# A change to a kernel

A Trainium2 kernel in Tile. Each change is traced through the code before it is run; then its result is given, and at the end why.

## The inputs

From the reference program:

~~~python
kernel_name = 'mk_hybrid_d1_jaxref_r4_5c62de'
~~~

The reference program's inputs, by name, type and shape:

~~~text
L0_attn_a_x: float32 [4, 512, 512]
L0_attn_a_gamma: float32 [512]
L0_attn_a_beta: float32 [512]
L0_attn_a_W1: float32 [128, 512]
L0_attn_a_b1: float32 [128]
L0_attn_a_W2: float32 [64, 128]
L0_attn_a_b2: float32 [64]
L0_attn_a_W3: float32 [1, 64]
L0_attn_a_b3: float32 [1]
L0_attn_a_Wqkv: float32 [192, 512]
L0_attn_a_bqkv: float32 [192]
L0_attn_a_Wout: float32 [512, 64]
L0_attn_a_bout: float32 [512]
L0_attn_b_W_attn: float32 [512, 1536]
L0_attn_b_W_proj: float32 [512, 512]
L0_attn_b_lambda_q1: float32 [512]
L0_attn_b_lambda_k1: float32 [512]
L0_attn_b_lambda_q2: float32 [512]
L0_attn_b_lambda_k2: float32 [512]
L0_ffn_w_gate_up: float32 [4096, 512]
L0_ffn_w_down: float32 [512, 2048]
~~~

## The kernel

This version passes the check below.

~~~python
from contextlib import ExitStack
import numpy as np
import concourse.bass as bass
import concourse.tile as tile
from concourse import bass_isa, mybir
from concourse._compat import with_exitstack
from concourse.masks import make_identity
F32 = mybir.dt.float32
F16 = mybir.dt.float16
I32 = mybir.dt.int32
U32 = mybir.dt.uint32
AF = mybir.ActivationFunctionType
ALU = mybir.AluOpType
AX = mybir.AxisListType
PSUM = bass.MemoryType.PSUM
DRAM = bass.MemoryType.DRAM
RED = bass_isa.ReduceOp
B, S, D = 4, 512, 512
NT = S // 128
KK = D // 128
INTER = 2048
NC = INTER // 128
TOPK = 51
ROUNDS = (TOPK + 7) // 8
GROUPS = (13, 13, 13, 12)
EPS = 1e-5
SX = 2.0 ** 10
PK_G, PK_B, PK_B1, PK_B2, PK_W3, PK_B3, PK_M1, PK_M2, PK_N = 0, 4, 8, 9, 10, 11, 12, 13, 14
@with_exitstack
def hybrid_block(ctx: ExitStack, tc: tile.TileContext, I, out, stage=99):
    nc = tc.nc
    V, A, P, T, SP = nc.vector, nc.scalar, nc.gpsimd, nc.tensor, nc.sync
    cpool = ctx.enter_context(tc.tile_pool(name="const", bufs=1))
    big = ctx.enter_context(tc.tile_pool(name="big", bufs=6))
    sm = ctx.enter_context(tc.tile_pool(name="small", bufs=2))
    ps = ctx.enter_context(tc.tile_pool(name="ps", bufs=3, space=PSUM))
    dram = ctx.enter_context(tc.tile_pool(name="dram", bufs=1, space=DRAM))
    def const(name, shape, dt=F32):
        return cpool.tile(shape, dt, name=name, tag=name)
    def bigt(name, shape=(128, NT, D), dt=F32):
        return big.tile(list(shape), dt, name=name, tag="big")
    def zt(name):
        return ps.tile([128, 512], F32, name=name, tag="z", bufs=2)
    def acct(name):
        return ps.tile([128, 512], F32, name=name, tag="acc", bufs=4)
    def mm(o, l, r, st, sp):
        T.matmul(o, l, r, start=st, stop=sp)
    pairp = ctx.enter_context(tc.tile_pool(name="pair", bufs=3))
    wst = ctx.enter_context(tc.tile_pool(name="wst", bufs=3))
    fp = ctx.enter_context(tc.tile_pool(name="ffn", bufs=2))
    def wtmp(name):
        return pairp.tile([128, 512], F32, name=name, tag="pt", bufs=6)
    ident = const("ident", [128, 128])
    make_identity(nc, ident)
    half = const("half", [128, 8])
    P.memset(half, 0.5)
    nhalf = const("nhalf", [128, 8])
    P.memset(nhalf, -0.5)
    ebase = const("ebase", [128, 2])
    P.memset(ebase, float(np.float32(np.e)))
    ones = const("ones", [128, 32])
    P.memset(ones, 1.0)
    pk = const("pk", [128, PK_N])
    SP.dma_start(pk, I["pk"])
    w1t = const("w1t", [128, KK, 128])
    SP.dma_start(w1t, I["w1t"])
    wqkv = const("wqkv", [128, KK, 192])
    SP.dma_start(wqkv, I["wqkv"])
    bqkv = const("bqkv", [128, 192])
    SP.dma_start(bqkv, I["bqkv"].to_broadcast([128, 192]))
    wout = const("wout", [65, D])
    SP.dma_start(wout, I["wout"])
    w2t = const("w2t", [128, 64])
    SP.dma_start(w2t, I["w2t"])
    xa_d = [dram.tile([128, NT, D], F32, name=f"xa{b}", tag=f"xa{b}") for b in range(B)]
    kv_d = [dram.tile([S, 128], F32, name=f"kv{b}", tag=f"kv{b}") for b in range(B)]
    wf_d = [dram.tile([128, 2, 1536], F16, name=f"wf{c}", tag=f"wf{c}") for c in range(NC)]
    wx_d = [dram.tile([128, 2, 2, 512], F16, name=f"wx{c}", tag=f"wx{c}") for c in range(8)]
    pw = const("pw", [128, 5])
    ipw = const("ipw", [128, 5])
    sc = const("sc", [128, 16])
    s_gu, s_d, s_a, s_p, s_w = (sc[:, i : i + 1] for i in range(5))
    c_tanh, c_down, c_exp, c_proj, c_kv, w_up, w_dn = (sc[:, i : i + 1] for i in range(5, 12))
    w2s = const("w2s", [128, 2, 64], F16)
    def pow2(dst, src, n):
        P.partition_all_reduce(dst, src, 128, RED.max)
        P.tensor_tensor(dst, dst, half[:, 0:n], ALU.pow)
        V.tensor_scalar(dst, dst, 1e-18, None, ALU.max)
        V.tensor_scalar(dst.bitcast(I32), dst.bitcast(I32), 0x7F800000, None, ALU.bitwise_and)
    def prep_w2():
        j2 = sm.tile([128, 64], F32, name="j2", tag="j2", bufs=1)
        n1 = const("n1", [128, 1])
        A.activation(j2, w2t, AF.Square, accum_out=n1)
        pow2(pw[:, 4:5], n1, 1)
        V.reciprocal(ipw[:, 4:5], pw[:, 4:5])
        V.tensor_scalar(s_w, ipw[:, 4:5], 2.0 ** 12, None, ALU.mult)
        V.tensor_scalar(w_up, ipw[:, 4:5], 2.0 ** 26, None, ALU.mult)
        V.tensor_scalar(w_dn, pw[:, 4:5], 2.0 ** -26, None, ALU.mult)
        wn = sm.tile([128, 64], F32, name="w2n", tag="j2", bufs=1)
        V.tensor_scalar(wn, w2t, s_w, -1.0, ALU.mult, ALU.mult)
        V.tensor_copy(w2s[:, 0, :], wn)
        V.tensor_tensor(w2s[:, 1, :], wn, w2s[:, 0, :], ALU.subtract)
    def prep_scales():
        n2 = sm.tile([128, 68], F32, name="n2", tag="pa", bufs=1)
        loads = [I["wgu"][t * 128 : (t + 1) * 128] for t in range(32)]
        loads += [I["wdn"][t * 128 : (t + 1) * 128, q * 512 : (q + 1) * 512] for t in range(4) for q in range(4)]
        loads += [I["wat"][t * 128 : (t + 1) * 128] for t in range(12)]
        loads += [I["wpr"][t * 128 : (t + 1) * 128] for t in range(4)]
        for i, src in enumerate(loads):
            w = wtmp(f"wn{i}")
            SP.dma_start(w, src)
            A.activation(w, w, AF.Square, accum_out=n2[:, i : i + 1])
        V.tensor_reduce(n2[:, 64:68], n2[:, 32:48].rearrange("p (t q) -> p t q", q=4), AX.X, ALU.add)
        nm = const("nm", [128, 4])
        for k, (lo, hi) in enumerate(((0, 32), (64, 68), (48, 60), (60, 64))):
            V.tensor_reduce(nm[:, k : k + 1], n2[:, lo:hi], AX.X, ALU.max)
        pow2(pw[:, 0:4], nm, 4)
        V.reciprocal(ipw[:, 0:4], pw[:, 0:4])
        for k, e in enumerate((9, 12, 9, 12)):
            V.tensor_scalar(sc[:, k : k + 1], ipw[:, k : k + 1], 2.0 ** e, None, ALU.mult)
        p = [pw[:, i : i + 1] for i in range(4)]
        V.tensor_scalar(c_tanh, p[0], 2.0 ** -20, None, ALU.mult)
        V.tensor_scalar(c_down, p[0], p[0], 2.0 ** -16, ALU.mult, ALU.mult)
        V.tensor_scalar(c_down, c_down, p[1], None, ALU.mult)
        V.tensor_scalar(c_proj, p[2], p[3], 2.0 ** -21, ALU.mult, ALU.mult)
        V.tensor_scalar(c_proj, c_proj, 0.8, None, ALU.mult)
    def prep_lambda():
        dt_ = sm.tile([128, 2], F32, name="ldot", tag="ldot", bufs=1)
        for i in range(2):
            lv = [wtmp(f"lam{i}_{j}") for j in range(2)]
            for j in range(2):
                k = 2 * j + i
                SP.dma_start(lv[j], I["lam"][:, k * D : (k + 1) * D].to_broadcast([128, D]))
            V.tensor_tensor(lv[0], lv[0], lv[1], ALU.mult)
            V.tensor_reduce(dt_[:, i : i + 1], lv[0], AX.X, ALU.add)
        ev = sm.tile([128, 2], F32, name="lexp", tag="lexp", bufs=1)
        P.tensor_tensor(ev, ebase, dt_, ALU.pow)
        lm = sm.tile([128, 4], F32, name="lmv", tag="lmv", bufs=1)
        lam, nlam, mx, ic = (lm[:, i : i + 1] for i in range(4))
        V.tensor_tensor(lam, ev[:, 0:1], ev[:, 1:2], ALU.subtract)
        V.tensor_scalar(lam, lam, 0.2, None, ALU.add)
        V.tensor_scalar(nlam, lam, -1.0, None, ALU.mult)
        V.tensor_tensor(mx, lam, nlam, ALU.max)
        V.tensor_scalar(mx, mx, 1.0, None, ALU.max)
        V.reciprocal(ic, mx)
        V.scalar_tensor_tensor(c_kv, pk[:, PK_M2 : PK_M2 + 1], nlam, pk[:, PK_M1 : PK_M1 + 1], ALU.mult, ALU.add)
        V.tensor_scalar(c_kv, c_kv, ic, 2.0 ** -15, ALU.mult, ALU.mult)
        V.tensor_scalar(c_exp, pw[:, 2:3], pw[:, 2:3], 2.0 ** -12, ALU.mult, ALU.mult)
        V.tensor_scalar(c_exp, c_exp, mx, None, ALU.mult)
    def wtile(name, n):
        return wst.tile([128, n], F16, name=name, tag="wst")
    def prep_split():
        jobs = [(I["wf"][c, :, q * 512 : (q + 1) * 512], wf_d[c][:, :, q * 512 : (q + 1) * 512], s_d if q == 2 else s_gu)
                for c in range(NC) for q in range(3)]
        jobs += [(I["wx"][:, c, :], wx_d[c // 2][:, :, c % 2, :], s_a if c < 12 else s_p) for c in range(16)]
        for i, (src, dst, s) in enumerate(jobs):
            w = wtmp(f"wr{i}")
            SP.dma_start(w, src)
            o = fp.tile([128, 2, 512], F16, name=f"ws{i}", tag="fh")
            A.activation(o[:, 0, :], w, AF.Copy, scale=s)
            V.scalar_tensor_tensor(o[:, 1, :], w, s, o[:, 0, :], ALU.mult, ALU.subtract)
            SP.dma_start(dst, o)
    def layernorm(name, src, dst, scale=1.0):
        st = sm.tile([128, NT, 6], F32, name=name + "st", tag="lnst")
        mv = sm.tile([128, NT, 2], F32, name=name + "mv", tag="lnmv")
        rs = sm.tile([128, 2, NT], F32, name=name + "rs", tag="lnrs")
        for t in range(NT):
            V.bn_stats(st[:, t, :], src[:, t, :])
        for t in range(NT):
            V.bn_aggr(mv[:, t, :], st[:, t, :])
        V.tensor_scalar(rs[:, 0, :], mv[:, :, 1], EPS, scale ** -2.0, ALU.add, ALU.mult)
        P.tensor_tensor(rs[:, 1, :], rs[:, 0, :], nhalf[:, 0:NT], ALU.pow)
        for t in range(NT):
            V.tensor_scalar(dst[:, t, :], src[:, t, :], mv[:, t, 0:1], rs[:, 1, t : t + 1], ALU.subtract, ALU.mult)
    st_a = {}
    def phase_a(b):
        x = bigt(f"x{b}")
        SP.dma_start(x, I["x"][b].rearrange("(t p) d -> p t d", p=128))
        xl = bigt(f"xl{b}")
        layernorm(f"ln0_{b}", x, xl)
        V.tensor_tensor(x, x, xl, ALU.add)
        SP.dma_start(xa_d[b], x)
        layernorm(f"ln1_{b}", xl, xl)
        xn = bigt(f"xnT{b}", (128, KK, S))
        for k in range(KK):
            tp = zt(f"xt{b}_{k}")
            for t in range(NT):
                T.transpose(tp[:, t * 128 : (t + 1) * 128], xl[:, t, k * 128 : (k + 1) * 128], ident)
            A.activation(xn[:, k, :], tp, AF.Identity, scale=pk[:, PK_G + k : PK_G + k + 1], bias=pk[:, PK_B + k : PK_B + k + 1])
        hp = zt(f"hp{b}")
        for k in range(KK):
            mm(hp, w1t[:, k, :], xn[:, k, :], k == 0, k == KK - 1)
        st = sm.tile([128, 6], F32, name=f"hst{b}", tag="hst")
        mv = sm.tile([128, 2], F32, name=f"hmv{b}", tag="hmv")
        V.bn_stats(st, hp[:, 0 : S // 2])
        V.bn_aggr(mv, st)
        ht = bigt(f"ht{b}", (128, 2, 2, S))
        hc, tr = ht[:, 0], ht[:, 1]
        V.tensor_scalar(hc[:, 0, :], hp, mv[:, 0:1], None, ALU.subtract)
        V.tensor_scalar(hc[:, 1, :], hc[:, 0, :], pk[:, PK_B1 : PK_B1 + 1], None, ALU.add)
        m1 = sm.tile([128, 6], F32, name=f"hm{b}", tag="hm")
        V.tensor_reduce(m1[:, 0:1], hc.rearrange("p a n -> p (a n)"), AX.X, ALU.max, apply_absolute_value=True)
        P.partition_all_reduce(m1[:, 1:2], m1[:, 0:1], 128, RED.max)
        V.tensor_scalar(m1[:, 1:2], m1[:, 1:2], 1e-18, None, ALU.max)
        V.tensor_scalar(m1[:, 1:2].bitcast(I32), m1[:, 1:2].bitcast(I32), 0x7F800000, None, ALU.bitwise_and)
        V.reciprocal(m1[:, 2:3], m1[:, 1:2])
        V.tensor_scalar(m1[:, 3:4], m1[:, 2:3], 2.0 ** 14, None, ALU.mult)
        V.tensor_scalar(m1[:, 4:5], m1[:, 2:3], w_up, pk[:, PK_B2 : PK_B2 + 1], ALU.mult, ALU.mult)
        V.tensor_scalar(m1[:, 5:6], m1[:, 1:2], w_dn, pk[:, PK_W3 : PK_W3 + 1], ALU.mult, ALU.mult)
        V.tensor_scalar(hc, hc, m1[:, 3:4], None, ALU.mult)
        V.tensor_scalar(tr.bitcast(I32), hc.bitcast(I32), -8192, None, ALU.bitwise_and)
        hw = pairp.tile([128, 2, S], F32, name=f"hw{b}", tag="hw", bufs=2)
        hv = hw.bitcast(F16).rearrange("p a (n t) -> p a n t", t=2)
        A.copy(hv[:, :, :, 1], tr)
        V.tensor_tensor(hv[:, :, :, 0], hc, tr, ALU.subtract)
        zp = zt(f"zp{b}")
        av = hw[:, 1, :].bitcast(F16).rearrange("p (g s k t) -> p g s k t", s=2, k=16, t=2)
        for n, (w, t) in enumerate(((0, 0), (1, 1), (0, 1))):
            for s in range(2):
                mm(zp[64 * s : 64 * s + 64, 0:256], w2s[:, w, :], av[:, :, s, :, t], n == 0, n == 2)
        zb = sm.tile([128, 256], F32, name=f"zb{b}", tag="zb")
        V.tensor_scalar(zb, zp[:, 0:256], -1.0, m1[:, 4:5], ALU.mult, ALU.add)
        w3 = sm.tile([128, 47], F32, name=f"w3{b}", tag="w3")
        P.memset(w3, 0.0)
        V.tensor_copy(w3[0:64, 15:16], m1[0:64, 5:6])
        V.tensor_copy(w3[64:128, 31:32], m1[64:128, 5:6])
        q = sm.tile([128, NT, 64], F32, name=f"q{b}", tag="q")
        kv = sm.tile([128, NT, 128], F32, name=f"kvs{b}", tag="kv", bufs=1)
        for t in range(NT):
            qp = zt(f"qp{b}_{t}")
            for k in range(KK):
                mm(qp[:, 0:192], xn[:, k, t * 128 : (t + 1) * 128], wqkv[:, k, :], k == 0, k == KK - 1)
            V.tensor_tensor(q[:, t, :], qp[:, 0:64], bqkv[:, 0:64], ALU.add)
            V.tensor_tensor(kv[:, t, :], qp[:, 64:192], bqkv[:, 64:192], ALU.add)
        SP.dma_start(kv_d[b].rearrange("(t p) e -> p t e", p=128), kv)
        st_a[b] = (hw, zb, w3, q)
    sims = {}
    def pair_tile(b, it):
        free = 4 * b + it < 6
        hw, zb, w3, _ = st_a[b]
        sim = ps.tile([128, S], F32, name=f"sim{b}_{it}", tag="sim", bufs=1)
        for k in range(16):
            rr = []
            for g in range(4):
                i1 = it * 128 + g * 32 + k
                m = pairp.tile([128, 2, S], F32, name=f"m{b}_{i1}", tag="m")
                V.tensor_scalar(m[:, 0, :], hw[:, 0, :], hw[:, 1, i1 : i1 + 1], None, ALU.min)
                V.tensor_scalar(m[:, 1, :], hw[:, 0, :], hw[:, 1, i1 + 16 : i1 + 17], None, ALU.min)
                mv = m.bitcast(F16).rearrange("p a (n t) -> p a n t", t=2)
                z = zt(f"z{b}_{i1}") if free and g % 3 else ps.tile([128, S], F32, name=f"z{b}_{i1}", tag="pz", bufs=1)
                for n, (w, t) in enumerate(((0, 0), (1, 1), (0, 1))):
                    for s in range(2):
                        mm(z[64 * s : 64 * s + 64, :], w2s[:, w, :], mv[:, s, :, t], n == 0, n == 2)
                r = pairp.tile([128, S], F32, name=f"r{b}_{i1}", tag="r", bufs=6)
                c = it * 64 + g * 16 + k
                A.activation(r, z, AF.Relu, bias=zb[:, c : c + 1])
                rr.append(r)
            for g in range(4):
                mm(sim[32 * g : 32 * g + 32, :], w3[:, 15 - k : 47 - k], rr[g], k == 0, k == 15)
        s = sm.tile([128, S], F32, name=f"sims{b}_{it}", tag="sims", bufs=2)
        A.activation(s, sim, AF.Identity, bias=pk[:, PK_B3 : PK_B3 + 1])
        dg = s[:, it * 128 : (it + 1) * 128]
        P.affine_select(dg, dg, [[-1, 128]], ALU.not_equal, 0.0, base=0, channel_multiplier=1)
        sims[b, it] = s
    gp = ctx.enter_context(tc.tile_pool(name="gath", bufs=5))
    aos = {}
    def topk_tile(b, it):
        s = sims.pop((b, it))
        idx = sm.tile([128, 8 * ROUNDS], U32, name=f"idx{b}_{it}", tag="idx")
        vm = sm.tile([128, 8 * ROUNDS], F32, name=f"vm{b}_{it}", tag="vm")
        for r in range(ROUNDS):
            sl = slice(8 * r, 8 * r + 8)
            V.max(vm[:, sl], s)
            V.max_index(idx[:, sl], vm[:, sl], s)
            if r + 1 < ROUNDS:
                V.match_replace(s, vm[:, sl], s, -3.0e38)
        q = st_a[b][3][:, it, :]
        sc_ = gp.tile([128, TOPK, 32], F32, name=f"sc{b}_{it}", tag="sc", bufs=1)
        gs = []
        lo = 0
        for gi, n in enumerate(GROUPS):
            g = gp.tile([128, 13, 128], F32, name=f"g{b}_{it}_{gi}", tag="g")
            for j in range(n):
                P.indirect_dma_start(
                    g[:, j, :], None, kv_d[b], bass.IndirectOffsetOnAxis(ap=idx[:, lo + j : lo + j + 1], axis=0))
            V.tensor_tensor(g[:, :n, 0:64], g[:, :n, 0:64], q.unsqueeze(1).to_broadcast([128, n, 64]), ALU.mult)
            V.tensor_tensor(sc_[:, lo : lo + n, :], g[:, :n, 0:32], g[:, :n, 32:64], ALU.add)
            gs.append((g, lo, n))
            lo += n
        mx = sm.tile([128, 2, 32], F32, name=f"mx{b}_{it}", tag="mx")
        V.tensor_reduce(mx[:, 0, :], sc_.rearrange("p n h -> p h n"), AX.X, ALU.max)
        V.tensor_tensor(sc_, sc_, mx[:, 0, :].unsqueeze(1).to_broadcast([128, TOPK, 32]), ALU.subtract)
        A.activation(sc_, sc_, AF.Exp, scale=float(1.0 / np.sqrt(2.0)))
        V.tensor_reduce(mx[:, 1, :], sc_.rearrange("p n h -> p h n"), AX.X, ALU.add)
        V.reciprocal(mx[:, 1, :], mx[:, 1, :])
        pa = sm.tile([128, 4, 64], F32, name=f"pa{b}_{it}", tag="pa", bufs=1)
        for gi, (g, lo, n) in enumerate(gs):
            pv = g[:, :n, 64:128]
            V.tensor_tensor(
                pv.rearrange("p n (d h) -> p n d h", d=2),
                pv.rearrange("p n (d h) -> p n d h", d=2),
                sc_[:, lo : lo + n, :].unsqueeze(2).to_broadcast([128, n, 2, 32]), ALU.mult)
            V.tensor_reduce(pa[:, gi, :], pv.rearrange("p n c -> p c n"), AX.X, ALU.add)
        ao = sm.tile([128, 64], F32, name=f"ao{b}_{it}", tag="ao", bufs=8)
        V.tensor_reduce(ao, pa.rearrange("p g c -> p c g"), AX.X, ALU.add)
        V.tensor_tensor(
            ao.rearrange("p (d h) -> p d h", d=2), ao.rearrange("p (d h) -> p d h", d=2),
            mx[:, 1, :].unsqueeze(1).to_broadcast([128, 2, 32]), ALU.mult)
        aos[b, it] = ao
    def out_a(b):
        X = big.tile([128, NT, D], F32, name=f"X{b}", tag="X", bufs=2)
        SP.dma_start(X, xa_d[b])
        for it in range(NT):
            tp = zt(f"aop{b}_{it}")
            T.transpose(tp[0:64, 0:128], aos.pop((b, it)), ident)
            at = sm.tile([65, 128], F32, name=f"at{b}_{it}", tag="at")
            P.memset(at[64:65, :], 1.0)
            A.copy(at[0:64, :], tp[0:64, 0:128])
            op = zt(f"op{b}_{it}")
            mm(op, at, wout, True, True)
            V.tensor_tensor(X[:, it, :], op, X[:, it, :], ALU.add)
        return X
    def normed_t(name, X):
        xh = bigt(name + "xh")
        layernorm(name, X, xh, scale=SX)
        xt = bigt(name + "xt", (128, 2, KK, S), F16)
        for t in range(NT):
            tp = zt(f"{name}t{t}")
            for k in range(KK):
                T.transpose(tp[:, k * 128 : (k + 1) * 128], xh[:, t, k * 128 : (k + 1) * 128], ident)
            tv = tp.rearrange("p (k n) -> p k n", k=KK)
            cs = slice(t * 128, (t + 1) * 128)
            A.copy(xt[:, 0, :, cs], tv)
            V.tensor_tensor(xt[:, 1, :, cs], tv, xt[:, 0, :, cs], ALU.subtract)
        return xt
    PARTS = ((0, 0), (0, 1), (1, 0))
    def ffn(name, X):
        xt = normed_t(name, X)
        acc = [acct(f"{name}a{t}") for t in range(NT)]
        for c in range(NC):
            w = wtile(f"{name}w{c}", 3072)
            SP.dma_start(w.rearrange("p (h n) -> p h n", h=2), wf_d[c])
            wg = w.rearrange("p (h n) -> p h n", h=2)[:, :, 0:1024].rearrange("p h (g k m) -> p h g k m", g=2, k=KK)
            wd = w.rearrange("p (h n) -> p h n", h=2)[:, :, 1024:1536]
            gu = []
            for g in range(2):
                z = zt(f"{name}z{c}_{g}")
                n = 0
                for (i, j) in PARTS:
                    for k in range(KK):
                        mm(z, wg[:, i, g, k, :], xt[:, j, k, :], n == 0, n == 11)
                        n += 1
                gu.append(z)
            t = fp.tile([128, S], F32, name=f"{name}t{c}", tag="ft")
            gs = fp.tile([128, 2, S], F32, name=f"{name}g{c}", tag="fg")
            A.activation(t, gu[0], AF.Tanh, scale=c_tanh)
            A.copy(gs[:, 0, :], gu[0])
            A.activation(gs[:, 1, :], gu[1], AF.Copy, scale=2.0 ** -35)
            V.scalar_tensor_tensor(t, t, 1.0, gs[:, 0, :], ALU.add, ALU.mult)
            V.tensor_tensor(t, gs[:, 1, :], t, ALU.mult)
            h = fp.tile([128, 2, S], F16, name=f"{name}h{c}", tag="fh")
            A.copy(h[:, 0, :], t)
            V.tensor_tensor(h[:, 1, :], t, h[:, 0, :], ALU.subtract)
            for n, (i, j) in enumerate(PARTS):
                for tt in range(NT):
                    mm(acc[tt], h[:, i, tt * 128 : (tt + 1) * 128], wd[:, j, :], c == 0 and n == 0, c == NC - 1 and n == 2)
            yield
        for tt in range(NT):
            V.scalar_tensor_tensor(X[:, tt, :], acc[tt], c_down, X[:, tt, :], ALU.mult, ALU.add)
    def attn_b(name, X):
        xt = normed_t(name, X)
        qk_d = []
        for g in range(4):
            w = wtile(f"{name}wq{g}", 2048).rearrange("p (h j k m) -> p h j k m", h=2, j=2, k=KK)
            SP.dma_start(w.rearrange("p h j k m -> p h j (k m)"), wx_d[g])
            qk_d.append(dram.tile([2, 2, 128, S], F16, name=f"{name}qkd{g}", tag="qkd", bufs=8))
            for a in range(2):
                z = zt(f"{name}qk{g}_{a}")
                n = 0
                for (i, j) in PARTS:
                    for k in range(KK):
                        mm(z, w[:, i, a, k, :], xt[:, j, k, :], n == 0, n == 11)
                        n += 1
                hl = fp.tile([128, 2, S], F16, name=f"{name}hl{g}_{a}", tag="fh")
                cs = 2.0 ** -13 if a == 0 else c_kv
                A.activation(hl[:, 0, :], z, AF.Copy, scale=cs)
                V.scalar_tensor_tensor(hl[:, 1, :], z, cs, hl[:, 0, :], ALU.mult, ALU.subtract)
                SP.dma_start(qk_d[g][a].rearrange("h p n -> p h n"), hl)
            yield
        def load2(nm, c):
            ws = []
            for kp in range(2):
                w = wtile(f"{name}{nm}{kp}", 2048).rearrange("p (h j n) -> p h j n", h=2, j=2)
                SP.dma_start(w, wx_d[c + kp])
                ws.append(w)
            return ws
        def rows(z, l, ws, t):
            n = 0
            for (i, j) in PARTS:
                for k in range(KK):
                    mm(z, l[:, i, k, t * 128 : (t + 1) * 128], ws[k // 2][:, j, k % 2, :], n == 0, n == 11)
                    n += 1
        v = bigt(name + "v", (128, NT, D))
        ws = load2("wv", 4)
        for t in range(NT):
            z = zt(f"{name}v{t}")
            rows(z, xt, ws, t)
            A.copy(v[:, t, :], z)
            yield
        def stack(g):
            qks = bigt(f"{name}qks{g}", (98, 2, 4, S), F16)
            qs, ks = qks[:, 0], qks[:, 1]
            for dst, a, order in ((qs, 0, (0, 0, 1)), (ks, 1, (0, 1, 0))):
                for r, part in enumerate(order):
                    SP.dma_start(dst[32 * r : 32 * r + 32], qk_d[g][a, part].rearrange("(h r) n -> r h n", h=4))
            P.memset(ks[96:98], 2.0 ** 11)
            nm = sm.tile([128, 4, 4], F32, name=f"{name}nm{g}", tag="nm")
            for h in range(4):
                for t in range(NT):
                    z = zt(f"{name}s{g}_{h}_{t}")
                    mm(z, qs[0:96, h, t * 128 : (t + 1) * 128], ks[0:96, h, :], True, True)
                    V.tensor_reduce(nm[:, h, t : t + 1], z, AX.X, ALU.max)
                yield
            ms = sm.tile([128, 32], F32, name=f"{name}ms{g}", tag="ms")
            mh = sm.tile([128, 16], F16, name=f"{name}mh{g}", tag="mh")
            nf = nm.rearrange("p h t -> p (h t)")
            V.tensor_scalar(nf, nf, -(2.0 ** -11), None, ALU.mult)
            V.tensor_copy(mh, nf)
            V.tensor_copy(ms[:, 0:16], mh)
            V.tensor_tensor(ms[:, 16:32], nf, mh, ALU.subtract)
            zm = zt(f"{name}mt{g}")
            T.transpose(zm[0:32, 0:128], ms, ident)
            mr = sm.tile([32, 128], F16, name=f"{name}mr{g}", tag="mr")
            A.copy(mr, zm[0:32, 0:128])
            for part in range(2):
                SP.dma_start(qs[96 + part : 97 + part].rearrange("o h (t n) -> o (h t) n", n=128), mr[16 * part : 16 * part + 16, :])
            stacks.append((qs, ks))
        stacks = []
        yield from stack(0)
        at = bigt(name + "ao", (128, 2, KK, S), F16)
        for g in range(4):
            if g < 3:
                yield from stack(g + 1)
            qs, ks = stacks[g]
            av = acct(f"{name}av{g}")
            al = acct(f"{name}al{g}")
            for st in range(NT):
                pt = [wtmp(f"{name}pt{g}_{st}_{h}") for h in range(4)]
                for h in range(4):
                    z = zt(f"{name}st{g}_{st}_{h}")
                    mm(z, ks[:, h, st * 128 : (st + 1) * 128], qs[:, h, :], True, True)
                    A.activation(pt[h], z, AF.Exp, scale=c_exp)
                for h in range(4):
                    c0 = (4 * g + h) * 32
                    mm(av[32 * h : 32 * h + 32, :], v[:, st, c0 : c0 + 32], pt[h], st == 0, st == NT - 1)
                for h in range(4):
                    mm(al[32 * h : 32 * h + 32, :], ones, pt[h], st == 0, st == NT - 1)
                yield
            rl = fp.tile([128, S], F32, name=f"{name}rl{g}", tag="ft")
            V.reciprocal(rl, al)
            V.scalar_tensor_tensor(rl, av, 2.0 ** -10, rl, ALU.mult, ALU.mult)
            A.copy(at[:, 0, g, :], rl)
            V.tensor_tensor(at[:, 1, g, :], rl, at[:, 0, g, :], ALU.subtract)
            yield
        ws = load2("wp", 6)
        for t in range(NT):
            z = zt(f"{name}p{t}")
            rows(z, at, ws, t)
            V.scalar_tensor_tensor(X[:, t, :], z, c_proj, X[:, t, :], ALU.mult, ALU.add)
            yield
    def tail(b):
        X = out_a(b)
        yield
        if stage >= 2:
            yield from ffn(f"f{b}", X)
        if stage >= 3:
            yield from attn_b(f"b{b}", X)
        if stage >= 4:
            yield from ffn(f"e{b}", X)
        SP.dma_start(out[b].rearrange("(t p) d -> p t d", p=128), X)
    def run(*gens):
        gens = list(gens)
        while gens:
            gens = [g for g in gens if next(g, True) is None]
    prep_w2()
    phase_a(0)
    phase_a(1)
    for it in range(NT):
        pair_tile(0, it)
        if it:
            topk_tile(0, it - 1)
        if it == 2:
            prep_scales()
            prep_lambda()
    topk_tile(0, NT - 1)
    prep_split()
    for it in range(NT):
        pair_tile(1, it)
    for b in range(B):
        if b + 2 < B:
            phase_a(b + 2)
        run(tail(b))
        for it in range(NT):
            if b + 1 < B:
                topk_tile(b + 1, it)
            if b + 2 < B:
                pair_tile(b + 2, it)
def _layouts(v):
    f = {k[3:]: np.ascontiguousarray(np.asarray(a)) for k, a in v.items()}
    perm = np.array([2 * h + d for d in range(2) for h in range(32)])
    wqkv = f["attn_a_Wqkv"].reshape(3, 64, D)[:, perm].reshape(192, D)
    bqkv = f["attn_a_bqkv"].reshape(3, 64)[:, perm].reshape(1, 192)
    kt = lambda w: w.T.reshape(KK, 128, -1).transpose(1, 0, 2)
    m1 = np.tile(np.repeat(np.array([1.0, 0.0], np.float32), 16), 4)[:, None]
    pk = np.concatenate(
        [f["attn_a_gamma"].reshape(KK, 128).T, f["attn_a_beta"].reshape(KK, 128).T, f["attn_a_b1"][:, None],
         np.tile(f["attn_a_b2"], 2)[:, None], np.tile(f["attn_a_W3"][0], 2)[:, None],
         np.broadcast_to(f["attn_a_b3"], (128, 1)), m1, 1.0 - m1], axis=1)
    wgu, wdn = f["ffn_w_gate_up"], f["ffn_w_down"]
    g = wgu.reshape(2, NC, 128, KK, 128).transpose(1, 4, 0, 3, 2).reshape(NC, 128, 1024)
    d = wdn.T.reshape(NC, 128, D)
    wat, wpr = f["attn_b_W_attn"], f["attn_b_W_proj"]
    c = np.arange(256).reshape(4, 4, 16)
    cols = []
    for t in range(4):
        for o in (0, 256):
            cols.append(np.concatenate([np.concatenate([c[t, h] + o, c[t, h] + o + 512]) for h in range(4)]))
    wx = [wat[:, i].reshape(KK, 128, 128).transpose(1, 0, 2).reshape(128, 512) for i in cols]
    wx += [wat[k * 128 : (k + 1) * 128, 1024:] for k in range(KK)]
    wx += [wpr[k * 128 : (k + 1) * 128] for k in range(KK)]
    lam = np.concatenate([f["attn_b_lambda_" + n] for n in ("q1", "q2", "k1", "k2")])[None]
    r = {
        "x": f["attn_a_x"], "pk": pk, "w1t": kt(f["attn_a_W1"]), "wqkv": kt(wqkv), "bqkv": bqkv,
        "wout": np.concatenate([f["attn_a_Wout"][:, perm].T, f["attn_a_bout"][None]]), "w2t": f["attn_a_W2"].T,
        "wgu": wgu, "wdn": wdn, "wat": wat.T, "wpr": wpr, "wf": np.concatenate([g, d], axis=2),
        "wx": np.stack(wx, axis=1), "lam": lam,
    }
    return {k: np.ascontiguousarray(a) for k, a in r.items()}
def kernel(**inputs):
    import concourse.bacc as bacc
    from concourse.bass_utils import run_bass_kernel_spmd
    arrays = _layouts(inputs)
    nc = bacc.Bacc("TRN2", target_bir_lowering=False, num_devices=1)
    I = {k: nc.dram_tensor(k, a.shape, mybir.dt.from_np(a.dtype), kind="ExternalInput").ap() for k, a in arrays.items()}
    out = nc.dram_tensor("out", (B, S, D), F32, kind="ExternalOutput").ap()
    with tile.TileContext(nc) as tc:
        hybrid_block(tc, I, out)
    r = run_bass_kernel_spmd(nc, [arrays], core_ids=[0])
    return r.results[0]["out"]
~~~

## The check

Each version is built for the chip and then run in the instruction-level simulator with its race detector on. The run must end, and the outputs must be finite and agree with the reference within bounds. A version can fail by a data race, a semaphore race, a deadlock, NaN or inf, wrong values, a read of memory that it has not written, or a refusal by the build. The simulator fills memory that was never written with NaN and refuses most reads of bytes that still belong to an earlier tile. Tile gives a tile its slot at its first write; tiles of one tag take their slots in the order in which the code first writes them, while other ready work may be reordered; a deadlock over slots is found when the kernel is built.

## Change 1, to the kernel above

~~~diff
--- before.py
+++ after.py
@@ -31,7 +31,7 @@
     nc = tc.nc
     V, A, P, T, SP = nc.vector, nc.scalar, nc.gpsimd, nc.tensor, nc.sync
     cpool = ctx.enter_context(tc.tile_pool(name="const", bufs=1))
-    big = ctx.enter_context(tc.tile_pool(name="big", bufs=6))
+    big = ctx.enter_context(tc.tile_pool(name="big", bufs=5))
     sm = ctx.enter_context(tc.tile_pool(name="small", bufs=2))
     ps = ctx.enter_context(tc.tile_pool(name="ps", bufs=3, space=PSUM))
     dram = ctx.enter_context(tc.tile_pool(name="dram", bufs=1, space=DRAM))
@@ -46,7 +46,7 @@
     def mm(o, l, r, st, sp):
         T.matmul(o, l, r, start=st, stop=sp)
     pairp = ctx.enter_context(tc.tile_pool(name="pair", bufs=3))
-    wst = ctx.enter_context(tc.tile_pool(name="wst", bufs=3))
+    wst = ctx.enter_context(tc.tile_pool(name="wst", bufs=2))
     fp = ctx.enter_context(tc.tile_pool(name="ffn", bufs=2))
     def wtmp(name):
         return pairp.tile([128, 512], F32, name=name, tag="pt", bufs=6)
@@ -209,7 +209,7 @@
         V.tensor_scalar(m1[:, 5:6], m1[:, 1:2], w_dn, pk[:, PK_W3 : PK_W3 + 1], ALU.mult, ALU.mult)
         V.tensor_scalar(hc, hc, m1[:, 3:4], None, ALU.mult)
         V.tensor_scalar(tr.bitcast(I32), hc.bitcast(I32), -8192, None, ALU.bitwise_and)
-        hw = pairp.tile([128, 2, S], F32, name=f"hw{b}", tag="hw", bufs=2)
+        hw = pairp.tile([128, 2, S], F32, name=f"hw{b}", tag="hw", bufs=4)
         hv = hw.bitcast(F16).rearrange("p a (n t) -> p a n t", t=2)
         A.copy(hv[:, :, :, 1], tr)
         V.tensor_tensor(hv[:, :, :, 0], hc, tr, ALU.subtract)
@@ -218,13 +218,13 @@
         for n, (w, t) in enumerate(((0, 0), (1, 1), (0, 1))):
             for s in range(2):
                 mm(zp[64 * s : 64 * s + 64, 0:256], w2s[:, w, :], av[:, :, s, :, t], n == 0, n == 2)
-        zb = sm.tile([128, 256], F32, name=f"zb{b}", tag="zb")
+        zb = sm.tile([128, 256], F32, name=f"zb{b}", tag="zb", bufs=4)
         V.tensor_scalar(zb, zp[:, 0:256], -1.0, m1[:, 4:5], ALU.mult, ALU.add)
-        w3 = sm.tile([128, 47], F32, name=f"w3{b}", tag="w3")
+        w3 = sm.tile([128, 47], F32, name=f"w3{b}", tag="w3", bufs=4)
         P.memset(w3, 0.0)
         V.tensor_copy(w3[0:64, 15:16], m1[0:64, 5:6])
         V.tensor_copy(w3[64:128, 31:32], m1[64:128, 5:6])
-        q = sm.tile([128, NT, 64], F32, name=f"q{b}", tag="q")
+        q = sm.tile([128, NT, 64], F32, name=f"q{b}", tag="q", bufs=4)
         kv = sm.tile([128, NT, 128], F32, name=f"kvs{b}", tag="kv", bufs=1)
         for t in range(NT):
             qp = zt(f"qp{b}_{t}")
@@ -236,7 +236,7 @@
         st_a[b] = (hw, zb, w3, q)
     sims = {}
     def pair_tile(b, it):
-        free = 4 * b + it < 6
+        free = b == 0
         hw, zb, w3, _ = st_a[b]
         sim = ps.tile([128, S], F32, name=f"sim{b}_{it}", tag="sim", bufs=1)
         for k in range(16):
@@ -468,43 +468,55 @@
             rows(z, at, ws, t)
             V.scalar_tensor_tensor(X[:, t, :], z, c_proj, X[:, t, :], ALU.mult, ALU.add)
             yield
-    def tail(b):
-        X = out_a(b)
-        yield
-        if stage >= 2:
-            yield from ffn(f"f{b}", X)
-        if stage >= 3:
-            yield from attn_b(f"b{b}", X)
-        if stage >= 4:
-            yield from ffn(f"e{b}", X)
+    def run(*gens):
+        for g in gens:
+            if len(gens) == 1:
+                for _ in g[0]:
+                    pass
+        if len(gens) > 1:
+            done = [0] * len(gens)
+            live = set(range(len(gens)))
+            while live:
+                i = min(live, key=lambda j: done[j] / gens[j][1])
+                if next(gens[i][0], True) is not None:
+                    live.discard(i)
+                done[i] += 1
+    def store(b, X):
         SP.dma_start(out[b].rearrange("(t p) d -> p t d", p=128), X)
-    def run(*gens):
-        gens = list(gens)
-        while gens:
-            gens = [g for g in gens if next(g, True) is None]
     prep_w2()
     phase_a(0)
     phase_a(1)
+    prep_scales()
     for it in range(NT):
         pair_tile(0, it)
         if it:
             topk_tile(0, it - 1)
         if it == 2:
-            prep_scales()
             prep_lambda()
     topk_tile(0, NT - 1)
     prep_split()
-    for it in range(NT):
-        pair_tile(1, it)
-    for b in range(B):
-        if b + 2 < B:
-            phase_a(b + 2)
-        run(tail(b))
+    phase_a(2)
+    phase_a(3)
+    X = {}
+    for b in range(1, B):
         for it in range(NT):
-            if b + 1 < B:
-                topk_tile(b + 1, it)
-            if b + 2 < B:
-                pair_tile(b + 2, it)
+            pair_tile(b, it)
+            if it:
+                topk_tile(b, it - 1)
+        topk_tile(b, NT - 1)
+        f = b - 1
+        X[f] = out_a(f)
+        run((ffn(f"f{f}", X[f]), 1))
+        if f < B - 2:
+            run((attn_b(f"b{f}", X[f]), 1))
+            run((ffn(f"e{f}", X[f]), 1))
+            store(f, X[f])
+    X[3] = out_a(3)
+    run((attn_b("b2", X[2]), 45), (ffn("f3", X[3]), 16))
+    run((ffn("e2", X[2]), 16), (attn_b("b3", X[3]), 45))
+    store(2, X[2])
+    run((ffn("e3", X[3]), 1))
+    store(3, X[3])
 def _layouts(v):
     f = {k[3:]: np.ascontiguousarray(np.asarray(a)) for k, a in v.items()}
     perm = np.array([2 * h + d for d in range(2) for h in range(32)])
@@ -543,7 +555,7 @@
     nc = bacc.Bacc("TRN2", target_bir_lowering=False, num_devices=1)
     I = {k: nc.dram_tensor(k, a.shape, mybir.dt.from_np(a.dtype), kind="ExternalInput").ap() for k, a in arrays.items()}
     out = nc.dram_tensor("out", (B, S, D), F32, kind="ExternalOutput").ap()
-    with tile.TileContext(nc) as tc:
+    with tile.TileContext(nc, schedule_with_timeline_sim=True) as tc:
         hybrid_block(tc, I, out)
     r = run_bass_kernel_spmd(nc, [arrays], core_ids=[0])
     return r.results[0]["out"]
~~~

### Trace

1. The diff, in order.
   - `big` goes from 6 to 5 slots.
   - `wst` goes from 3 to 2 slots.
   - `hw`, `zb`, `w3` and `q` go from 2 to 4 slots.
   - `free` becomes `b == 0`, which decides whether two of four pair tiles use tag "z" or "pz".
   - `tail` is removed, and `run` now takes (generator, weight) pairs. `store` is new.
   - `prep_scales` moves before the pair loop. `phase_a(2)` and `phase_a(3)` move up.
   - The batch loop is rewritten. The last part interleaves `attn_b("b2")` with `ffn("f3")`, then `ffn("e2")` with `attn_b("b3")`.
   - `TileContext` gets `schedule_with_timeline_sim=True`.

2. Space. A "big" slot is 4·512·4 = 8192 B per partition, so one fewer saves 8192. A `wst` slot is 3072·2 = 6144 B, saved once. Added: `hw` 2·4096 = 8192, `zb` 2·1024 = 2048, `q` 2·1024 = 2048, `w3` 2·188 = 376. The net is 12664 − 14336 = −1672 B before padding of the small tiles, so SBUF use does not grow meaningfully. PSUM tags are unchanged: z 2, acc 4, sim 1, pz 1, which is all 8 banks.

3. Do the per-batch tiles survive? `st_a[b] = (hw, zb, w3, q)` is now live for b = 1, 2, 3 together after `phase_a(3)`; four slots hold them. `kv_d` and `xa_d` have one tag per batch. Closed by `bufs=4` and `tag=f"kv{b}"`.

4. The moved `prep_scales`. It reads `half` (memset earlier) and `I[...]`, and writes `pw[:, 0:4]`, `c_tanh`, `c_down`, `c_proj`. `prep_lambda` reads `pw[:, 2:3]` later. Its `n2` shares tag "pa" with one slot, and its last read is the `nm` reductions, ahead of the first `pa`. Nothing reads a scale before it is written: `prep_split` still comes after both.

5. The batch loop. For b = 1: `pair_tile(1,0)`, `pair_tile(1,1)`, `topk_tile(1,0)`, and so on. "sims" has 2 slots, and at most two are live. "ao" has 8 slots: batch 0's four and batch 1's four, then `out_a(0)` pops batch 0's before batch 2 needs slots. "X" has 2 slots: X0 is stored before X1's successor needs room. X2 and X3 coexist at the end, which uses exactly two, after `store(1, X[1])`. With `run((gen, 1))` the inner loop exhausts `g[0]`. That part holds.

6. "big" at 5 slots. `phase_a` holds x, xl, xnT, ht: four. In `attn_b` alone the peak is v, two `qks`, `ao`: four after `xt` is released. With `f3`'s `xt` beside it, five. It just fits, so "big" alone does not block.

7. The interleaved run, weights 45 and 16. `i = min(live, key=lambda j: done[j] / gens[j][1])`. The first call goes to attn, the second to ffn. Yields in `attn_b`: 4 (qk groups), 4 (v rows), 4 (`stack(0)`), 4 (`stack(1)`), so 16 before the first score/value step. Call 17 runs the end of `stack(1)` and then g = 0, st = 0. With ffn at 6 done (0.375), attn calls 16 (15/45 = 0.333) and 17 (16/45 = 0.356) are made; then 17/45 = 0.378 exceeds 0.375 and ffn chunk c = 6 follows. With 7 done (0.4375), attn calls 18, 19 and 20 follow: st = 1, 2, 3.

8. Are there enough "acc" slots? `acc = [acct(f"{name}a{t}") for t in range(NT)]` for `f3` gets all four at chunk 0 through `mm(acc[tt], ...)`. Each is read by `V.scalar_tensor_tensor(X[:, tt, :], acc[tt], c_down, ...)` only after c = 15. `attn_b` call 17 writes `av = acct(f"{name}av{g}")`, the fifth tile of a four-slot tag. So the first `av` matmul waits for `f3`'s tail, which still lacks chunks 6 to 15. By itself this only delays attn, if ffn can go on.

9. Can ffn go on? Tag "pt" has 6 slots. st = 0 fills four `pt` through `A.activation(pt[h], z, AF.Exp, scale=c_exp)`; these are released only after `mm(av...)` and `mm(al...)`, both blocked. The four score z tiles of st = 0 are drained, so chunk 6 gets its z slots and runs. Then st = 1 comes: `pt` h = 0, 1 take slots five and six. For h = 2 the score matmul writes a z slot, but its Exp has no `pt` slot; likewise h = 3 takes the other z slot. Both z slots ("z", `bufs=2`) are now held by tiles whose only reader waits for `pt`.

10. Chunk 7 of `f3` needs `zt(f"{name}z{c}_{g}")`. In code order these come after the st = 1 (and st = 2, 3) scores, and tiles of one tag are first written in code order, so reordering cannot let chunk 7's z go ahead. The cycle is: ffn chunk 7 waits for z; z waits for the Exp of st = 1 h = 2; that waits for a `pt` slot; `pt` waits for the `av` matmul; `av` waits for an acc slot; acc waits for ffn's final read after chunk 15. Nothing leaves the cycle.

11. Did the old code avoid this? There `run(tail(b))` ran `ffn` to its end before `attn_b`, so the four acc tiles had been read before `av` was first written. The second interleave, with `e2`, would meet the same problem in its own form.

12. The remaining item is `schedule_with_timeline_sim=True`; its effect lies outside the printed lines. It cannot alter slot counts in the kernel. The PSUM read rules are untouched: the Trainium skill's PSUM page says there are 8 banks per partition, and the tags take all of them, so there is no spare bank to serve a fifth accumulator.

13. Weighing: steps 2 to 6 close. Steps 8 to 10 give a slot cycle certain for the printed order, independent of timing. The forecast is a deadlock over slots, expected to be found while the kernel is built, at the interleave of `attn_b("b2")` with `ffn("f3")`.

Verdict before the run: it deadlocks (chance of passing: 4 in 100).

### Result

The version deadlocked.

~~~text
DeadlockException: Deadlock detected!
Tile f3w2_24790 (needed by I-24791, InstDMACopy from kernel.py::342) is waiting for a slot of tag 'wst' of pool 'wst' (bufs=2); all of that tag's slots are held by b2wv0_24758, b2wv1_24760.
If the tiles on a line above must be live at the same time, raise bufs= for their tag or give some of them another tag.
  line 558, in kernel: with tile.TileContext(nc, schedule_with_timeline_sim=True) as tc:
~~~

## Trying a fix

f3w2 needs a 'wst' slot, and b2wv0 and b2wv1 hold both (bufs=2). In the 45:16 run, attn call 5 executes load2("wv", 4) and row 0, call 6 row 1; then f3 chunk 2 loads f3w2. Rows 2 and 3, the last readers of both wv tiles, need z tiles that come after chunk 2's z tiles, and those wait for f3w2. The new interleave with `wst` at 2 set it off. No yield may fall while a load2 pair is held; the "wp" rows have the same slip. Restoring a third slot costs 6144 B, so the yields are the cheaper place. Steps 8 to 10 name a separate acc cycle: av and al need banks beside ffn's four. Tags "sim" and "pz" serve, since no pair tile is interleaved with attn_b.

~~~diff
--- before.py
+++ after.py
@@ -407,5 +407,4 @@
             rows(z, xt, ws, t)
             A.copy(v[:, t, :], z)
-            yield
         def stack(g):
             qks = bigt(f"{name}qks{g}", (98, 2, 4, S), F16)
@@ -443,6 +442,6 @@
                 yield from stack(g + 1)
             qs, ks = stacks[g]
-            av = acct(f"{name}av{g}")
-            al = acct(f"{name}al{g}")
+            av = ps.tile([128, S], F32, name=f"{name}av{g}", tag="sim", bufs=1)
+            al = ps.tile([128, S], F32, name=f"{name}al{g}", tag="pz", bufs=1)
             for st in range(NT):
                 pt = [wtmp(f"{name}pt{g}_{st}_{h}") for h in range(4)]
@@ -468,5 +467,4 @@
             rows(z, at, ws, t)
             V.scalar_tensor_tensor(X[:, t, :], z, c_proj, X[:, t, :], ALU.mult, ALU.add)
-            yield
     def run(*gens):
         for g in gens:
~~~

Every wst, z and pt tile is now released by work of its own generator step, so two wst slots suffice. The four acc slots serve ffn alone; av and al release their one-slot tags before the next group. PSUM stays at 8 banks and SBUF does not grow. "big" peaks at exactly five: the ffn's xt, v, two qks and ao. The remaining risk is that tight count or an effect of the timeline scheduling. Chance of passing: 86 in 100.

The patched version passed the check.

The run confirms that nothing else blocks the build, though the patched version was not run on a chip. The patch cures the fault for the check. It gives up interleaving inside the v and projection rows, and one-slot "sim" and "pz" limit overlap between groups. "the "wp" rows have the same slip": in the failed version they are attn calls 45 to 48, and the last ffn weight load, chunk 15's, comes after call 43, so none falls between them. With the four v yields gone they would be calls 41 to 44, and that load would fall between rows 2 and 3 while both wp tiles are held; the first hunk makes this hunk necessary. No hunk ran alone.

## Why change 1 failed

The deciding rule is the stated slot rule: tiles of one tag are first written in code order, so a reader whose own PSUM tile comes later in that order cannot run ahead to free a weight slot. In the original, `run(tail(b))` passed one generator, so no ffn load fell between v rows, and `wst` had a third slot. That the z order closes the loop rests on this rule; the message names only the weight tiles.

On a chip. The build stops while the instructions are being ordered, so no program exists and nothing reaches a chip.

The trace in hindsight. The forecast was right, but by another cause: the trace blamed acc, z and pt slots, while the message names 'wst', met earlier, at chunk 2.

Step 2 treats the cut only as space ("saved once"), and no step tests its lifetimes; step 13's "steps 2 to 6 close" is therefore false, since two slots do not suffice when a pair is held across a yield and an ffn load falls between its rows.

Step 12's "there is no spare bank to serve a fifth accumulator" is false: all pair tiles are finished by then, and the patched version puts `av` and `al` under tags "sim" and "pz".

The call counts in step 7 recount correctly. The cycle of steps 8 to 10 follows from the printed code but was not run on its own; the patched version removes it with those two tags.

To carry over. When generators that ran one after another are interleaved, list for every shared tag the tiles held across a yield, and check whether the other generator's next tile of that tag fits before the holder's last reader, whose own tiles may queue behind it.
